# A change to a kernel

A Trainium2 kernel in raw Bass. Each change is traced through the code before it is run; then its result is given, and at the end why.

## The inputs

From the reference program:

~~~python
kernel_name = 'mk_sandwich_d1_jaxref_r8_c51f67'
~~~

The reference program's inputs, by name, type and shape:

~~~text
L0_attn_hidden_states: float32 [1, 1024, 256]
L0_attn_q_a_w: float32 [192, 256]
L0_attn_q_a_ln_w: float32 [192]
L0_attn_q_b_w: float32 [3072, 192]
L0_attn_kv_a_w: float32 [1088, 256]
L0_attn_kv_a_ln_w: float32 [64]
L0_attn_kv_b_w: float32 [4096, 64]
L0_attn_o_w: float32 [256, 2048]
L0_attn_sp_q_w: float32 [256, 256]
L0_attn_sp_k_w: float32 [256, 256]
L0_attn_sp_v_w: float32 [256, 256]
L0_attn_sp_o_w: float32 [256, 256]
L0_attn_gate_w: float32 [2, 256]
L0_attn_gate_b: float32 [2]
L0_ffn_up_kernel: float32 [256, 1024]
L0_ffn_up_bias: float32 [1024]
L0_ffn_down_kernel: float32 [1024, 256]
L0_ffn_down_bias: float32 [256]
~~~

## The kernel

This version passes the check below. Parts that the changes do not touch are left out, as marked.

~~~python
# ... lines 1 to 4 stand in the diff
F32 = mybir.dt.float32
F32R = mybir.dt.float32r
I32 = mybir.dt.int32
ALU = mybir.AluOpType
ACT = mybir.ActivationFunctionType
AX = mybir.AxisListType.X
P = 128
S, HID = 1024, 256
H, NOPE, ROPE, DV = 16, 128, 64, 128
DQ = NOPE + ROPE
QR, LAT = 192, 64
PH, PD = 16, 16
F = 1024
NT = S // P
NK = HID // P
NP = H // 2
HALF = 512
# ... lines 22 to 25 left out
def prologue(nc, a, d, g):
# ... lines 27 to 43 left out
    with ExitStack() as ctx:
        def sb(name, shape, dt=F32):
            return ctx.enter_context(nc.sbuf_tensor(name, shape, dt))
        def sem(name):
            return ctx.enter_context(nc.semaphore(name))
        bank = [ctx.enter_context(nc.psum_tensor(f"a_bank{i}", [P, HALF], F32)) for i in range(8)]
        xn = sb("xn", [P, NT, HID])
        xT = sb("xT", [P, NK, S])
# ... lines 52 to 55 left out
        kpe_nat = sb("kpe_nat", [P, NP, HID])
        wqn = sb("wqn", [P, H, QR])
        wpe = sb("wpe", [P, NP, 256])
# ... lines 59 to 61 left out
        kpT = sb("kpT", [P, NK, S])
        aq = [sb("aq0", [P, NP, 256]), sb("aq1", [P, NP, 256])]
        split_hi = sb("split_hi", [P, S], F32R)
        split_lo = sb("split_lo", [P, S], F32R)
        m1 = sb("m1", [P, NT, W1])
        cT = sb("cT", [P, S])
# ... lines 68 to 104 left out
        def evacuated(eng, n):
            for s, flag in ((ev_act, True), (ev_dve, False)):
                count = sum(b == flag for b in by_act[:n + 1])
                if count:
                    eng.wait_ge(s, count)
        block = ctx.enter_context(nc.Block())
        @block.sync
        def _(sp):
# ... lines 113 to 125 left out
            for h in range(2):
                rows = heads[NOPE:DQ].rearrange("d (n two) r -> d n two r", two=2)[:, :, h, :]
                at = slice(64 * h, 64 * h + 64)
                sp.dma_start(wpe[at, :, 0:QR], rows).then_inc(s_wq, 16)
                sp.dma_start(wpe[at, :, QR:256], rows[:, :, P:QR]).then_inc(s_wq, 16)
# ... lines 131 to 135 left out
            sp.dma_start(g["cos"][:, :], a["rope"][0]).then_inc(s_const, 16)
            sp.dma_start(g["sin"][:, :], a["rope"][1]).then_inc(s_const, 16)
            stage = d["wst"].rearrange("n p (c j) -> p n c j", j=P)
            def store_weights(c):
                sp.wait_ge(wsplit_hi, c + 1)
                sp.wait_ge(wsplit_lo, c + 1)
                for lo, t in enumerate((split_hi, split_lo)):
                    if c < 2:
                        sp.dma_start(stage[:, :, 8 + 2 * c + lo, :],
                                     t[:, :].bitcast(F32).rearrange("p (n j) -> p n j", j=P)).then_inc(wstored, 16)
                    else:
                        kind, q = (c - 2) // 2, (c - 2) % 2
                        v = t[:, :].bitcast(F32).rearrange("p (n b j) -> p n b j", b=2, j=P)
                        for b in range(2):
                            sp.dma_start(stage[:, 4 * q:4 * q + 4, 4 * b + 2 * kind + lo, :],
# ... lines 151 to 153 left out
            for i in range(8):
                w, m, h = jobs[first_spqk + i][1:]
                sp.wait_ge(ev_dve, sum(not b for b in by_act[:first_spqk + i + 1]))
                for lo, t in enumerate((sp_hi, sp_lo)):
                    sp.dma_start(d["spqk"][w, lo, m * P:(m + 1) * P, h * HALF:(h + 1) * HALF],
# ... lines 159 to 169 left out
        def _(pool):
            pool.memset(g["mhalf"][:, :], -0.5).then_inc(pool_own, 1)
            pool.wait_ge(stat, 2 * NT)
            pool.tensor_scalar(rstd[:, :], mv[:, :, 1], 1e-5, None, ALU.add).then_inc(pool_own, 1)
# ... lines 174 to 176 left out
            pool.tensor_scalar(rms[:, :, :], ssq[:, :, :], 1e-6, None, ALU.add).then_inc(pool_own, 1)
# ... lines 178 to 181 left out
        def _(pe):
            def transposes(n, blocks):
                at = 0
# ... lines 185 to 190 left out
            for n, job in enumerate(jobs):
# ... lines 192 to 245 left out
                elif kind in ("qm0T", "qm1T"):
                    r = slice(0, P) if kind == "qm0T" else slice(P, 256)
                    pe.wait_ge(norm_ready, 1)
                    transposes(n, [m1[:, 4 * job[1] + j, r] for j in range(4)])
                elif kind == "cT":
# ... lines 251 to 276 left out
        def hi_of(n):
# ... lines 278 to 280 left out
            cols = slice(job[1] * HALF, (job[1] + 1) * HALF)
            return (g["qm0h"] if job[0] == "qm0T" else g["qm1"])[:, cols]
# ... lines 283 to 286 left out
        def _(act):
            def weight_hi(c):
# ... lines 289 to 291 left out
                act.activation(split_hi[:, :], chunks[c], ACT.Copy).then_inc(wsplit_hi, 1)
            for n, job in enumerate(jobs):
                if job[0] in split:
# ... lines 295 to 298 left out
                    act.activation(hi_of(n), bank[n % 8][:, :], ACT.Copy).then_inc(hi_ready, 1)
                elif by_act[n]:
                    act.wait_ge(pe_job, n + 1)
                    act.activation(*plain(n), ACT.Copy).then_inc(ev_act, 1)
                if n == last("xT") + 2:
                    evacuated(act, last("xT"))
                    act.activation(g["xh"][:, :, :], xT[:, :, :], ACT.Copy).then_inc(hi_ready, 1)
# ... lines 306 to 323 left out
            for b in range(4):
                rows = slice(64, P) if b % 2 == 0 else slice(0, 64)
                act.activation(g["kh"][rows, b, :], cT[rows, :], ACT.Copy).then_inc(hi_ready, 1)
            act.activation(g["sel"][0:64, :], g["sel_f"][0:64, :], ACT.Copy).then_inc(hi_ready, 1)
        @block.vector
        def _(dve):
# ... lines 330 to 335 left out
            def weight_lo(c):
                dve.wait_ge(wsplit_hi, c + 1)
                dve.tensor_tensor(split_lo[:, :], chunks[c], split_hi[:, :].bitcast(F32),
                                  ALU.subtract).then_inc(wsplit_lo, 1)
# ... lines 340 to 347 left out
            for t in range(NT):
                dve.tensor_scalar(xn[:, t, :], xn[:, t, :], mv[:, t, 0:1], rstd[:, t:t + 1],
                                  ALU.subtract, ALU.mult).then_inc(xn_ready, 1)
            for n, job in enumerate(jobs):
                kind = job[0]
                if kind in split:
                    his[0] += 1
                    dve.wait_ge(hi_ready, 1 + his[0])
                    src, hi = bank[n % 8], hi_of(n)
                    if kind == "spqk":
                        lo = sp_lo[:, (n - first_spqk) % 2, :]
                        dve.tensor_tensor(lo, src[:, :], hi.bitcast(F32), ALU.subtract).then_inc(ev_dve, 1)
                    elif kind == "qm0T":
                        lo = g["qm0l"][:, job[1] * HALF:(job[1] + 1) * HALF]
                        dve.tensor_tensor(lo, src[:, :], hi.bitcast(F32), ALU.subtract).then_inc(ev_dve, 1)
                    else:
                        dve.tensor_tensor(hi[64:P, :], src[64:P, :], hi[64:P, :].bitcast(F32),
                                          ALU.subtract).then_inc(ev_dve, 1)
                elif not by_act[n]:
                    dve.wait_ge(pe_job, n + 1)
                    dve.tensor_copy(*plain(n)).then_inc(ev_dve, 1)
                if n == last("xT") + 4:
                    dve.wait_ge(hi_ready, 1)
                    link(dve.tensor_tensor(g["xl"][:, :, :], xT[:, :, :], g["xh"][:, :, :].bitcast(F32), ALU.subtract))
                if n == last("kpT") + 2:
                    dve.wait_ge(rms_ready, 1)
                    dve.wait_ge(s_ln, 48)
                    for t in range(NT):
                        for r in (0, 64):
                            ins = dve.scalar_tensor_tensor(cdup[:, t, r:r + 64], m1[:, t, QR:QR + LAT],
                                                           rms[:, 1, t:t + 1], lnkv[:, :], ALU.mult, ALU.mult)
                    link(ins)
                    for t in range(NT):
                        ins = dve.scalar_tensor_tensor(m1[:, t, 0:QR], m1[:, t, 0:QR], rms[:, 0, t:t + 1],
                                                       lnq[:, :], ALU.mult, ALU.mult)
                    link(ins)
                    link(dve.tensor_copy(m1[:, :, QR:256], m1[:, :, P:QR]))
                    dve.tensor_tensor(gl[:, :, :], m1[:, :, 256:258],
                                      gate_b[:, :].unsqueeze(1).broadcast_to((P, NT, 2)), ALU.add).then_inc(norm_ready, 1)
                    dve.wait_ge(norm_ready, 1)
                    link(dve.tensor_reduce(gmax[:, :], gl[:, :, :], AX, ALU.max))
                    dve.tensor_tensor(gl[:, :, :], gl[:, :, :], gmax[:, :].unsqueeze(2).broadcast_to((P, NT, 2)),
                                      ALU.subtract).then_inc(logits, 1)
# ... lines 391 to 397 left out
            link(dve.tensor_reduce(gsum[:, :], gl[:, :, :], AX, ALU.add))
            link(dve.reciprocal(gsum[:, :], gsum[:, :]))
            link(dve.tensor_tensor(gates[:, :, :], gl[:, :, :], gsum[:, :].unsqueeze(2).broadcast_to((P, NT, 2)),
                                   ALU.mult))
            for b in range(4):
                dve.wait_ge(hi_ready, 2 + his[0] + b)
                rows = slice(64, P) if b % 2 == 0 else slice(0, 64)
# ... lines 405 to 445 stand in the diff
    NS = 16
    slots = range(NP + 2)
    xs = [x_steps(v) for v in slots]
    x_index = {}
    for v in slots:
# ... lines 451 to 456 stand in the diff
        def ps(name):
            return ctx.enter_context(nc.psum_tensor(name, [P, HALF], F32))
        def sem(name):
            return ctx.enter_context(nc.semaphore(name))
        st = [ps(f"st{i}") for i in range(4)]
        xb = [ps(f"xb{i}") for i in range(2)]
        pvm = ps("pvm")
        pvp = ps("pvp")
        kh, kl = g["kh"], g["kl"]
# ... lines 466 to 472 stand in the diff
        ep = sb("ep", [P, 8, HALF])
        acc = sb("acc", [P, 2, HALF])
        pq = sb("pq", [P, 2, 2, HALF], F32R)
        pk = sb("pk", [P, 2, 2, S], F32R)
        vp = sb("vp", [P, 2, NT, 4, 32])
        ones = sb("ones", [P, 64])
        mr = sb("mr", [64, S], F32R)
        mrp = sb("mrp", [4, HALF], F32R)
        m2 = sb("m2", [P, 2, 2, 4, 2])
        ms = sb("ms", [P, 2, 4, 2])
# ... lines 483 to 495 stand in the diff
        pvp_done = sem("pvp_done")
        added = sem("added")
        raw_ready = sem("raw_ready")
        lat_hi = sem("lat_hi")
        cos_done = sem("cos_done")
        turned = [sem(f"turned{i}") for i in range(2)]
        sin_done = sem("sin_done")
        roped = sem("roped")
        rope_hi = sem("rope_hi")
        rope_lo = sem("rope_lo")
        mm_part = sem("mm_part")
# ... lines 507 to 524 stand in the diff
        def x_bank(v, tile):
# ... lines 526 to 536 stand in the diff
                quad, half, b = v // 2, v % 2, v % 2
                for w, to, cols in ((0, pq, slice(half * HALF, (half + 1) * HALF)), (1, pk, slice(0, S))):
                    for j in range(2):
                        for slot in range(3):
                            lo = int(slot == (2 if w == 0 else 1))
                            src = d["spqk"][w, lo, 64 * quad:64 * quad + 64, cols].rearrange(
                                "(t j p) n -> j p t n", j=2, p=PD)[j]
                            at = 64 * j + PD * slot
                            sp.dma_start(to[at:at + PD, b, :, :].bitcast(F32), src).then_inc(stack_in[v % 2], 16)
            def load_vp(v):
                src = d["vp"].rearrange("p (t n e) -> p t n e", t=NT, e=PD)[:, :, 4 * (v // 2):4 * (v // 2) + 4, :]
                for t in range(NT):
                    sp.dma_start(vp[:, v % 2, t, :, 0:PD], src[:, t]).then_inc(vp_in[v % 2], 16)
            def load_weights(v):
                sp.dma_start(wst[:, v % 2, :, :].rearrange("p c j -> p (c j)").bitcast(F32), d["wst"][v]).then_inc(wst_in[v % 2], 16)
            def turn(v, u):
                n = 4 * v + u
                sp.wait_ge(raw_ready, 6 * v + UNIT[u][-1] + 1)
                if n >= 2:
# ... lines 556 to 562 stand in the diff
                if v < NP:
                    if v >= 2:
                        sp.wait_ge(st_ready, 64 * (v - 1))
                    load_stacks(v)
                    if v + 1 < NP:
                        if v >= 1:
                            x_wait(sp, v - 1, ("P", 5))
                        load_weights(v + 1)
                    turn(v, 0)
                if v >= 2:
                    sp.wait_ge(ctx_ready, 2 * (v - 2) + 2)
                    sp.dma_start(d["ctx"][v - 2, :, HALF:S], rec[:, :]).then_inc(ctx_stored, 16)
                if v < NP:
# ... lines 576 to 592 stand in the diff
                                     mrp[hh:hh + 1, :].bitcast(F32)).then_inc(mrow_in, 16)
            sp.wait_ge(ctx_stored, 16 * 2 * NP)
            sp.wait_ge(pat_stored, 16 * NP)
        @block.gpsimd
        def _(pool):
            pool.memset(vp[:, :, :, :, PD:32], 1.0).then_inc(init, 1)
            pool.memset(ones[:, :], 1.0).then_inc(init, 1)
            def turn_sin(v, u):
                n = 4 * v + u
# ... lines 602 to 607 stand in the diff
                    pool.wait_ge(e_ready, 64 * it + 4 * (NT * q + kt) + 2 * h + 1)
                    if kt == 1:
                        if q == 1:
                            x_wait(pool, it + 1, ("S", 0))
                        elif it >= 1:
                            x_wait(pool, it + 1, ("S", 1))
                        first = em[:, (j - 2) % 8, :]
                    else:
                        pool.wait_ge(added, adds(it, q, kt - 1, h))
                        first = acc[:, h, :]
# ... lines 618 to 625 stand in the diff
        def _(act):
            def produce(v, i):
# ... lines 628 to 645 stand in the diff
                act.wait_ge(roped, n + 1)
                for h in range(2):
                    rows = slice(64 * h, 64 * h + 64)
                    to = (qh if u < 2 else kh)[rows, 2 * (v % 2) + h, half]
                    act.activation(to, rc[rows, n % 2, :], ACT.Copy).then_inc(rope_hi, 1)
            for v in slots:
                it = v - 1
                for s in range(NS):
                    if s == 1 and v >= 2 or s == 9 and 1 <= v <= NP:
# ... lines 655 to 658 left out
                        act.activation(ctxr[:, :], pvm[:, :], ACT.Copy).then_inc(ctx_out, 1)
                    if s == 2 and v >= 2:
                        act.wait_ge(pvp_done, NT * (v - 1))
# ... lines 662 to 667 stand in the diff
                            j = 32 * it + 2 * s + x // 2
                            act.wait_ge(st_ready, n + 1)
                            if j >= 8:
                                if x % 2 == 0:
                                    act.wait_ge(pvm_done, j - 7)
                                    o = j - 8
                                    act.wait_ge(added, adds(o // 32, o % 32 // 16, o % 16 // 2, o % 2))
                                else:
                                    act.wait_ge(pvp_done, (j - 8) // 4 + 1)
                            if x % 2 == 0:
                                act.activation(em[:, j % 8, :], st[n % 4][:, :], ACT.Exp,
                                               scale=MAIN_SCALE).then_inc(e_ready, 1)
# ... lines 680 to 688 stand in the diff
        def _(dve):
            dve.memset(pk[:, :, :, :].bitcast(F32), -1.0).then_inc(init, 1)
            dve.memset(pq[:, :, :, :].bitcast(F32), 0.0).then_inc(init, 1)
            def produce(v, i):
                tile, n = x_bank(v, ("P", i)), 6 * v + i
                u = next(u for u in range(4) if i in UNIT[u])
                half = slice((u % 2) * HALF, (u % 2 + 1) * HALF)
                un = 4 * v + u
                if un >= 2:
                    dve.wait_ge(rope_lo, 2 * (un - 1))
                if i < 4:
                    h = i % 2
                    pe_rows = slice(64 * h, 64 * h + 64)
                    lat_rows = slice(64 - 64 * h, P - 64 * h)
                    dve.wait_ge(raw_ready, n + 1)
                    dve.tensor_tensor(rc[pe_rows, un % 2, :], tile[pe_rows, :], g["cos"][pe_rows, half],
                                      ALU.mult).then_inc(cos_done, 1)
# ... lines 706 to 794 stand in the diff
            def passes(out, pairs, sem_):
                for n, (w, x) in enumerate(pairs):
                    mm = pe.matmul(out, w, x, start=(n == 0), stop=(n == len(pairs) - 1))
                mm.then_inc(sem_, 1)
            def main_scores(it, s, h):
                n = 64 * it + 4 * s + 2 * h
                q, kt, b = s // NT, s % NT, 2 * (it % 2) + h
                if n >= 4:
                    pe.wait_ge(e_ready, n - 3)
                keys, queries = slice(kt * P, (kt + 1) * P), slice(q * HALF, (q + 1) * HALF)
                at = 32 * (it % 2)
                passes(st[n % 4][:, :], [
                    (kh[:, b, keys], qh[:, b, queries]), (kh[:, b, keys], ql[:, b, queries]),
                    (kl[:, b, keys], qh[:, b, queries]), (sel[at:at + 2, h * P:(h + 1) * P], mr[at:at + 2, queries]),
                ], st_ready)
            def pattern_scores(it, s, x):
                n = 64 * it + 4 * s + 2 * x + 1
                if n >= 4:
                    pe.wait_ge(e_ready, n - 3)
                hh, kt = 2 * (s % 2) + x, s // 2
                rows = slice(64 * x, 64 * x + 3 * PD + 1)
                passes(st[n % 4][:, :], [(pk[rows, it % 2, hh // 2, kt * P:(kt + 1) * P],
                                          pq[rows, it % 2, hh // 2, :])], st_ready)
            def main_values(it, s):
                q, kt = s // NT, s % NT
                if kt == 0 and (it or q):
                    pe.wait_ge(ctx_out, 2 * it + q)
                for h in range(2):
                    pe.wait_ge(e_ready, 64 * it + 4 * s + 2 * h + 1)
                    pe.matmul(pvm[64 * h:64 * h + 64, :], cdup[:, kt, 0:LAT], em[:, (2 * s + h) % 8, :],
                              start=(kt == 0), stop=(kt == NT - 1)).then_inc(pvm_done, 1)
            def pattern_values(it, kt):
                if kt == 0:
                    pe.wait_ge(vp_in[it % 2], 16 * NT * (it // 2 + 1))
                    if it:
                        pe.wait_ge(pat_out, it)
                pe.wait_ge(e_ready, 64 * it + 4 * (2 * kt + 1) + 4)
                for hh in range(4):
                    mm = pe.matmul(pvp[32 * hh:32 * hh + 32, :], vp[:, it % 2, kt, hh, :], ep[:, (4 * kt + hh) % 8, :],
                                   start=(kt == 0), stop=(kt == NT - 1))
                mm.then_inc(pvp_done, 1)
            def x_tile(v, tile):
                kind, i = tile
# ... lines 838 to 844 stand in the diff
                    w = [wst[:, b, c, :] for c in range(NW)]
                    if i < 4:
                        half = slice((i // 2) * HALF, (i // 2 + 1) * HALF)
                        o = 4 * (i % 2)
                        qm0h, qm0l, qm1 = g["qm0h"][:, half], g["qm0l"][:, half], g["qm1"]
                        passes(out[:, :], [(w[o], qm0h), (w[o + 1], qm0h), (w[o], qm0l), (w[o + 2], qm1[:, half]),
                                           (w[o + 3][0:64, :], qm1[0:64, half])], x_ready)
                    else:
                        half = slice((i - 4) * HALF, (i - 3) * HALF)
                        pairs = []
                        for k in range(NK):
                            xh, xl = g["xh"][:, k, half], g["xl"][:, k, half]
                            pairs += [(w[8 + 2 * k], xh), (w[9 + 2 * k], xh), (w[8 + 2 * k], xl)]
                        passes(out[:, :], pairs, x_ready)
                elif kind == "pm":
                    if i == 0:
                        pe.wait_ge(stack_in[v % 2], 16 * NSTACK * (v // 2 + 1))
                    hh, kt, t = i % 4, i // 4 % 2, i // 8
                    rows = slice(64 * (hh % 2), 64 * (hh % 2) + 3 * PD)
                    passes(out[:, :], [(pq[rows, b, hh // 2, t * P:(t + 1) * P],
                                        pk[rows, b, hh // 2, kt * HALF:(kt + 1) * HALF])], x_ready)
                elif kind == "mm":
                    if i == 0:
# ... lines 868 to 873 stand in the diff
                    pair = v - 1 if i else v
                    pe.wait_ge(mm_ready, 2 * pair + i + 1)
                    for t in range(4):
                        mm = pe.matmul(out[0:2, t * P:(t + 1) * P], ms[:, i, t, :], ident[:, :], start=True, stop=True)
                    mm.then_inc(x_ready, 1)
                elif kind == "pT":
# ... lines 880 to 884 left out
                elif kind == "S":
                    it = v - 2 if i else v - 1
                    for h in range(2):
                        pe.wait_ge(added, adds(it, i, NT - 1, h))
                        mm = pe.matmul(out[64 * h:64 * h + 64, :], ones[:, :], acc[:, h, :], start=True, stop=True)
                    mm.then_inc(x_ready, 1)
# ... lines 891 to 906 stand in the diff
                            pattern_values(it, (s - 3) // 2)
                    if v >= 2:
                        if s == 0:
# ... lines 910 to 916 stand in the diff
    jobs = [("oT", j) for j in range(8)] + [("spoT", j) for j in range(2)]
    jobs += [("vo", j) for j in range(4)]
    jobs += [("o", t) for t in range(NT)]
# ... lines 920 to 927 left out
    with ExitStack() as ctx:
        def sb(name, shape, dt=F32):
            return ctx.enter_context(nc.sbuf_tensor(name, shape, dt))
        def sem(name):
            return ctx.enter_context(nc.semaphore(name))
        bank = [ctx.enter_context(nc.psum_tensor(f"c_bank{i}", [P, HALF], F32)) for i in range(8)]
        ctx_all = sb("ctx_all", [P, NP, S])
        pat_all = sb("pat_all", [P, 4, S])
# ... lines 936 to 940 left out
        vo = sb("vo", [P, NP, HID])
# ... lines 942 to 949 left out
        x2h = sb("x2h", [P, NK, S], F32R)
        x2l = sb("x2l", [P, NK, S], F32R)
# ... lines 952 to 986 left out
        def evacuated(eng, n):
            for s, flag in ((ev_act, True), (ev_dve, False)):
                count = sum(b == flag for b in by_act[:n + 1])
                if count:
                    eng.wait_ge(s, count)
        block = ctx.enter_context(nc.Block())
        @block.sync
        def _(sp):
# ... lines 995 to 1003 left out
            for n in range(NP):
# ... lines 1005 to 1017 left out
        def _(pool):
            pool.memset(spo_nat[:, :, :, :, :], 0.0).then_inc(zeroed, 1)
            for n, (kind, t) in enumerate(order):
                pool.wait_ge(var_ready, n + 1)
                pool.tensor_scalar(rstd[:, kind, t:t + 1], mv[:, kind, t, 1:2], 1e-5, None, ALU.add).then_inc(pool_own, 1)
# ... lines 1023 to 1026 left out
        def _(pe):
            def transposes(n, blocks):
                for j, src in enumerate(blocks):
                    mm = pe.transpose(bank[n % 8][:, j * P:(j + 1) * P], src, ident[:, :])
                mm.then_inc(pe_job, 1)
            for n, job in enumerate(jobs):
# ... lines 1033 to 1039 left out
                elif kind == "spoT":
# ... lines 1041 to 1043 left out
                elif kind == "vo":
# ... lines 1045 to 1051 left out
                elif kind == "o":
                    t = slice(job[1] * P, (job[1] + 1) * P)
                    evacuated(pe, last("vo"))
                    pe.wait_ge(ctx_in, 256)
                    for j in range(NP):
                        pe.matmul(o[:, 0:HID], ctx_all[:, j, t], vo[:, j, :], start=(j == 0), stop=(j == NP - 1))
# ... lines 1058 to 1060 left out
                elif kind == "xT":
# ... lines 1062 to 1064 left out
                elif kind == "up":
                    q, m = job[1:]
                    half = slice(q * HALF, (q + 1) * HALF)
                    pe.wait_ge(quant, 1)
                    evacuated(pe, index[("xT", 1, q)])
                    for i, (k, x) in enumerate([(k, x) for k in range(NK) for x in (x2h, x2l)]):
                        mm = pe.matmul(o[:, :], wup[:, k, m * P:(m + 1) * P], x[:, k, half], start=(i == 0), stop=(i == 3))
                    mm.then_inc(pe_job, 1)
                elif kind == "down":
# ... lines 1074 to 1084 left out
        def _(act):
            ups = 0
            for n, job in enumerate(jobs):
                kind, o = job[0], bank[n % 8]
                if not by_act[n]:
                    if kind == "xT":
                        k, q = job[1:]
                        act.wait_ge(pe_job, n + 1)
                        act.activation(x2h[:, k, q * HALF:(q + 1) * HALF], o[:, :], ACT.Copy).then_inc(x2_hi, 1)
                    continue
                act.wait_ge(pe_job, n + 1)
                if kind == "oT":
                    act.activation(oT[:, 2 * job[1]:2 * job[1] + 2, :].rearrange("p h n -> p (h n)"), o[:, :],
                                   ACT.Copy).then_inc(ev_act, 1)
                elif kind == "spoT":
                    act.activation(spoT[:, 2 * job[1]:2 * job[1] + 2, :].rearrange("p h n -> p (h n)"), o[:, :],
                                   ACT.Copy).then_inc(ev_act, 1)
                elif kind == "vo":
                    act.activation(vo[:, 2 * job[1]:2 * job[1] + 2, :].rearrange("p h n -> p (h n)"), o[:, :],
                                   ACT.Copy).then_inc(ev_act, 1)
# ... lines 1105 to 1121 left out
        def _(dve):
            count = [0]
            def link(ins):
                count[0] += 1
                ins.then_inc(own, 1)
                dve.wait_ge(own, count[0])
            def quantize(natural, result, loaded, done):
                dve.wait_ge(loaded, 16)
                link(dve.transpose(wcode[:, :], natural))
                if done is not None:
                    dve.engine_nop().then_inc(done, 1)
# ... lines 1133 to 1167 left out
            dve.engine_nop().then_inc(dn_free, 1)
            for t in range(NT):
# ... lines 1170 to 1175 left out
                dve.scalar_tensor_tensor(y[:, t % 2, :], o[:, 0:HID], gates[:, t, 0:1], y[:, t % 2, :],
                                         ALU.mult, ALU.add).then_inc(ev_dve, 1)
# ... lines 1178 to 1183 left out
            for q in range(2):
                for k in range(NK):
                    n = index[("xT", k, q)]
                    half = slice(q * HALF, (q + 1) * HALF)
                    dve.wait_ge(x2_hi, 2 * q + k + 1)
                    dve.tensor_tensor(x2l[:, k, half], bank[n % 8][:, :], x2h[:, k, half].bitcast(F32),
                                      ALU.subtract).then_inc(ev_dve, 1)
            blocks, spread = quantize(wtmp[:, :], wdn, dn_in, None)
            codes(wdn[:, :, :].rearrange("p k n -> p (k n)"), blocks, spread, wtmp[:, :])
            for q in range(2):
                for m in range(8):
                    i = 8 * q + m
                    dve.wait_ge(h_full, i + 1)
                    dve.wait_ge(ev_act, sum(by_act[:index[("up", q, m)] + 1]))
                    dve.tensor_tensor(hlo[:, m, :], hf[:, m % 2, :], hhi[:, m, :].bitcast(F32),
                                      ALU.subtract).then_inc(h_lo, 1)
                for j in (2 * q, 2 * q + 1):
# ... lines 1201 to 1210 left out
                    for t in range(2):
# ... lines 1212 to 1214 left out
                        dve.tensor_tensor(x2[:, tt, :], res[:, tt, :], y[:, t, :], ALU.add).then_inc(y_ready, 1)
# ... lines 1216 to 1225 left out
        return nc.dram_tensor(name, shape, dt, kind="Internal").ap()
# ... lines 1227 to 1234 left out
        def sb(name, shape, dt=F32):
            return ctx.enter_context(nc.sbuf_tensor(name, shape, dt))
# ... lines 1237 to 1251 left out
def constants():
# ... lines 1253 to 1261 left out
    rope = np.stack([np.concatenate([c] * 4), np.concatenate([-s, s] * 2)]).astype(f32)
# ... lines 1263 to 1280 left out
~~~

## The check

Each version is built for the chip and then run in the instruction-level simulator with its race detector on. The run must end, and the outputs must be finite and agree with the reference within bounds. A version can fail by a data race, a semaphore race, a deadlock, NaN or inf, wrong values, a read of memory that it has not written, or a refusal by the build. The simulator fills memory that was never written with NaN and refuses most reads of bytes that still belong to an earlier tile. The race detector takes semaphore waits and drains, with what follows from them, as order. Queue order serves between TensorE's matmuls and transposes, except in the row-tile case below; on another engine it does not order a compute instruction's write after an earlier compute instruction's read, whatever the distance. It also counts as data races, when nothing orders them, two engines on one PSUM bank and 32-partition quadrant, reads included; two matmuls from different row tiles of one tiling mode into one bank and quadrant; and two Pool instructions in which different Q7 cores both read or both write the same 16 partitions, the cores being counted from each operand's start partition. A wait on an engine's compute instruction covers its earlier compute instructions. Most reads of SBUF or PSUM bytes last written under another tensor's name are refused, padding included.

## Change 1, to the kernel above

~~~diff
--- before.py
+++ after.py
@@ -1,4 +1,5 @@
 from contextlib import ExitStack
+from itertools import islice
 import numpy as np
 import concourse.bass as bass
 from concourse import mybir
@@ -405,41 +406,44 @@
                 ins = dve.tensor_tensor(g["kl"][rows, b, :], cT[rows, :], g["kh"][rows, b, :].bitcast(F32), ALU.subtract)
             link(ins)
 X_STEPS = [
-    [("P", 0)],
-    [("mT", 1), ("S", 1), ("P", 1)],
-    [("P", 2)] + [("pm",)] * 2,
-    [("P", 3)] + [("pm",)] * 2,
-    [("P", 4)] + [("pm",)] * 3,
-    [("pm",)] * 5,
-    [("P", 5)] + [("pm",)] * 4,
-    [("pm",)] * 5,
-    [("pm",)] * 6,
-    [("S", 0)] + [("pm",)] * 5,
-    [("pT", 0), ("pT", 1)] + [("mm",)] * 5,
-    [("mm",)] * 6,
-    [("mm",)] * 6,
-    [("mT", 0)] + [("mm",)] * 5,
-    [("mm",)] * 5,
-    [("mm",)] * 5,
+    [("mm", 3), ("P", 0)],
+    [("S", 1), ("mm", 3), ("P", 1)],
+    [("mm", 3), ("P", 2)],
+    [("mm", 3), ("P", 3)],
+    [("pm", 3), ("P", 4)],
+    [("pm", 3), ("P", 5)],
+    [("mT", 1), ("pm", 4)],
+    [("pm", 5)],
+    [("pm", 5)],
+    [("S", 0), ("pm", 4)],
+    [("pm", 4)],
+    [("pm", 4)],
+    [("pT", 0), ("pT", 1), ("mm", 4)],
+    [("mm", 6)],
+    [("mm", 6)],
+    [("mT", 0), ("mm", 4)],
 ]
+MM_LATE = 20
+BY_ACT = ("mT", "pT", "S")
 def x_steps(v):
-    count = {"pm": 0, "mm": 0}
+    count = {"pm": 0, "mm": MM_LATE}
     steps = []
     for tiles in X_STEPS:
         step = []
-        for tile in tiles:
-            if tile[0] in count:
-                tile = (tile[0], count[tile[0]])
-                count[tile[0]] += 1
-            here = v <= NP - 1
-            if tile == ("mT", 1):
-                here = 1 <= v <= NP
-            elif tile == ("S", 0):
-                here = 1 <= v <= NP
-            elif tile == ("S", 1):
-                here = v >= 2
-            if here:
-                step.append(tile)
+        for kind, n in tiles:
+            numbers = [n]
+            if kind in count:
+                numbers = [(count[kind] + i) % 32 for i in range(n)]
+                count[kind] += n
+            for i in numbers:
+                if (kind, i) == ("mT", 1) or kind == "mm" and i >= MM_LATE:
+                    here = 1 <= v <= NP
+                elif kind == "S":
+                    here = v >= 2 if i else 1 <= v <= NP
+                else:
+                    here = v < NP
+                if here:
+                    step.append((kind, i))
         steps.append(step)
     return steps
 def attention(nc, a, d, g):
@@ -451,6 +455,7 @@
         for step in xs[v]:
             for tile in step:
                 x_index[(v, *tile)] = len(x_index)
+    x_tiles = [(t[0], t[1:]) for t in x_index]
     with ExitStack() as ctx:
         def sb(name, shape, dt=F32):
             return ctx.enter_context(nc.sbuf_tensor(name, shape, dt))
@@ -466,7 +471,7 @@
         qh = sb("qh", [P, 4, S], F32R)
         ql = sb("ql", [P, 4, S], F32R)
         wst = sb("wst", [P, 2, NW, P], F32R)
-        raw = sb("raw", [P, HALF])
+        raw = sb("raw", [P, 2, HALF])
         rot = sb("rot", [P, 2, HALF])
         rc = sb("rc", [P, 2, HALF])
         em = sb("em", [P, 8, HALF])
@@ -483,13 +488,15 @@
         m2p = sb("m2p", [P, 4, 4, 2])
         msp = sb("msp", [P, 4, 4])
         ctxr = sb("ctxr", [P, HALF])
+        sums = sb("sums", [P, HALF])
         rec = sb("rec", [P, HALF])
         pvr = sb("pvr", [P, HALF])
         prec = sb("prec", [P, HALF])
         ident, sel, cdup = g["ident"], g["sel"], g["cdup"]
         init = sem("init")
         x_ready = sem("x_ready")
-        x_free = sem("x_free")
+        x_dve = sem("x_dve")
+        x_act = sem("x_act")
         st_ready = sem("st_ready")
         e_ready = sem("e_ready")
         pvm_done = sem("pvm_done")
@@ -507,18 +514,16 @@
         mm_ready = sem("mm_ready")
         pm_part = sem("pm_part")
         pm_ready = sem("pm_ready")
-        mr_ready = sem("mr_ready")
-        mrp_ready = sem("mrp_ready")
         mrow_in = sem("mrow_in")
         wst_in = [sem(f"wst_in{i}") for i in range(2)]
         stack_in = [sem(f"stack_in{i}") for i in range(2)]
         vp_in = [sem(f"vp_in{i}") for i in range(2)]
         ctx_out = sem("ctx_out")
-        rec_ready = sem("rec_ready")
+        rec_part = sem("rec_part")
         ctx_ready = sem("ctx_ready")
         ctx_stored = sem("ctx_stored")
         pat_out = sem("pat_out")
-        pat_own = sem("pat_own")
+        pat_part = sem("pat_part")
         pat_ready = sem("pat_ready")
         pat_stored = sem("pat_stored")
         block = ctx.enter_context(nc.Block())
@@ -526,11 +531,15 @@
             return xb[x_index[(v, *tile)] % 2]
         def x_wait(eng, v, tile):
             eng.wait_ge(x_ready, x_index[(v, *tile)] + 1)
+        def x_emptied(eng, v, tile):
+            kind = tile[0] in BY_ACT
+            n = sum((t[1] in BY_ACT) == kind and i <= x_index[(v, *tile)] for t, i in x_index.items())
+            eng.wait_ge(x_act if kind else x_dve, n)
         def adds(it, q, kt, h):
             return 28 * it + 14 * q + 2 * (max(kt, 1) - 1) + h + 1
         NSTACK = 12
         UNIT = [(0, 1), (2, 3), (4,), (5,)]
-        FIN = {2: 0, 4: 1, 5: 2, 7: 3}
+        FIN = {3: 0, 5: 1, 6: 2, 7: 3}
         @block.sync
         def _(sp):
             def load_stacks(v):
@@ -556,7 +565,7 @@
                     sp.wait_ge(roped, n - 1)
                 for b in range(4):
                     o = b ^ 1
-                    sp.dma_start(rot[32 * b:32 * b + 32, n % 2, :], raw[32 * o:32 * o + 32, :]).then_inc(turned[n % 2], 16)
+                    sp.dma_start(rot[32 * b:32 * b + 32, n % 2, :], raw[32 * o:32 * o + 32, n % 2, :]).then_inc(turned[n % 2], 16)
             sp.wait_ge(init, 4)
             load_weights(0)
             for v in slots:
@@ -576,17 +585,18 @@
                     if v >= 2:
                         sp.wait_ge(pvp_done, NT * (v - 1))
                     load_vp(v)
+                    turn(v, 1)
                 if v >= 2:
                     sp.wait_ge(pat_ready, v - 1)
                     sp.dma_start(d["pat"][v - 2], prec[:, :]).then_inc(pat_stored, 16)
                 if v < NP:
-                    for u in (1, 2, 3):
+                    for u in (2, 3):
                         turn(v, u)
                 if 1 <= v <= NP:
                     sp.wait_ge(ctx_ready, 2 * (v - 1) + 1)
                     sp.dma_start(d["ctx"][v - 1, :, 0:HALF], rec[:, :]).then_inc(ctx_stored, 16)
                 if v < NP:
-                    sp.wait_ge(mrp_ready, 2 * v + 2)
+                    x_emptied(sp, v, ("pT", 1))
                     for hh in range(4):
                         at = 64 * (hh % 2) + 3 * PD
                         sp.dma_start(pq[at:at + 1, v % 2, hh // 2, :].bitcast(F32),
@@ -602,6 +612,28 @@
                 half = slice((u % 2) * HALF, (u % 2 + 1) * HALF)
                 pool.wait_ge(turned[n % 2], 64 * (n // 2 + 1))
                 pool.tensor_tensor(rot[:, n % 2, :], rot[:, n % 2, :], g["sin"][:, half], ALU.mult).then_inc(sin_done, 1)
+            def rope(v, u):
+                n = 4 * v + u
+                pool.wait_ge(sin_done, n + 1)
+                if u < 2:
+                    pool.wait_ge(cos_done, 4 * v + 2 * u + 2)
+                else:
+                    x_emptied(pool, v, ("P", UNIT[u][0]))
+                pool.tensor_tensor(rc[:, n % 2, :], rc[:, n % 2, :], rot[:, n % 2, :], ALU.add).then_inc(roped, 1)
+            def rope_lo_of(v, u, s):
+                n = 4 * v + u
+                if v:
+                    it, t = (v - 1, s - 1)
+                    pool.wait_ge(added, adds(it, t // NT, t % NT, 1))
+                half = slice((u % 2) * HALF, (u % 2 + 1) * HALF)
+                hi, lo = (qh, ql) if u < 2 else (kh, kl)
+                for h in range(2):
+                    rows = slice(64 * h, 64 * h + 64)
+                    pool.wait_ge(rope_hi, 2 * n + h + 1)
+                    pool.tensor_tensor(lo[rows, 2 * (v % 2) + h, half], rc[rows, n % 2, :],
+                                       hi[rows, 2 * (v % 2) + h, half].bitcast(F32),
+                                       ALU.subtract).then_inc(rope_lo, 1)
+                pool.wait_ge(rope_lo, 2 * n + 2)
             def add(it, q, kt):
                 for h in range(2):
                     j = 2 * (NT * q + kt) + h
@@ -618,8 +650,11 @@
                     pool.tensor_tensor(acc[:, h, :], first, em[:, j % 8, :], ALU.add).then_inc(added, 1)
             for v in slots:
                 for s in range(NS):
+                    if v < NP and s - 1 in FIN:
+                        rope_lo_of(v, FIN[s - 1], s)
                     if v < NP and s in FIN:
                         turn_sin(v, FIN[s])
+                        rope(v, FIN[s])
                     if 1 <= v <= NP and s % NT:
                         add(v - 1, s // NT, s % NT)
         @block.scalar
@@ -628,18 +663,38 @@
                 tile, n = x_bank(v, ("P", i)), 6 * v + i
                 x_wait(act, v, ("P", i))
                 u = next(u for u in range(4) if i in UNIT[u])
-                if i == UNIT[u][0] and 4 * v + u:
-                    before = 4 * v + u - 1
-                    act.wait_ge(turned[before % 2], 64 * (before // 2 + 1))
+                un = 4 * v + u
+                if i == UNIT[u][0] and un >= 2:
+                    act.wait_ge(turned[un % 2], 64 * (un // 2))
                 if i < 4:
                     h, half = i % 2, slice((i // 2) * HALF, (i // 2 + 1) * HALF)
                     pe_rows = slice(64 * h, 64 * h + 64)
                     lat_rows = slice(64 - 64 * h, P - 64 * h)
-                    act.activation(raw[pe_rows, :], tile[pe_rows, :], ACT.Copy).then_inc(raw_ready, 1)
+                    act.activation(raw[pe_rows, un % 2, :], tile[pe_rows, :], ACT.Copy).then_inc(raw_ready, 1)
                     act.activation(qh[lat_rows, 2 * (v % 2) + h, half], tile[lat_rows, :],
                                    ACT.Copy).then_inc(lat_hi, 1)
                 else:
-                    act.activation(raw[:, :], tile[:, :], ACT.Copy).then_inc(raw_ready, 1)
+                    act.activation(raw[:, un % 2, :], tile[:, :], ACT.Copy).then_inc(raw_ready, 1)
+            def x_tile(v, tile):
+                kind, i = tile
+                if kind == "P":
+                    produce(v, i)
+                if kind not in BY_ACT:
+                    return
+                x_wait(act, v, tile)
+                src = x_bank(v, tile)
+                if kind == "mT":
+                    at = 32 * ((v - i) % 2)
+                    act.activation(mr[at:at + 2, i * HALF:(i + 1) * HALF], src[0:2, :], ACT.Copy).then_inc(x_act, 1)
+                elif kind == "pT":
+                    if v:
+                        act.wait_ge(mrow_in, 64 * v)
+                    act.activation(mrp[:, 256 * i:256 * i + 256], src[0:4, 0:256], ACT.Copy).then_inc(x_act, 1)
+                elif kind == "S":
+                    n = 2 * (v - 2) + 1 if i else 2 * (v - 1)
+                    if n:
+                        act.wait_ge(rec_part, 4 * n)
+                    act.activation(sums[:, :], src[:, :], ACT.Copy).then_inc(x_act, 1)
             def rope_hi_of(v, u):
                 n = 4 * v + u
                 half = slice((u % 2) * HALF, (u % 2 + 1) * HALF)
@@ -662,6 +717,7 @@
                         if v > 2:
                             act.wait_ge(pat_ready, v - 2)
                         act.activation(pvr[:, :], pvp[:, :], ACT.Copy).then_inc(pat_out, 1)
+                    tiles = iter(xs[v][s])
                     if 0 <= it < NP:
                         for x in range(4):
                             n = 64 * it + 4 * s + x
@@ -680,9 +736,10 @@
                             else:
                                 act.activation(ep[:, j % 8, :], st[n % 4][:, :], ACT.Exp,
                                                scale=PAT_SCALE).then_inc(e_ready, 1)
-                    for tile in xs[v][s]:
-                        if tile[0] == "P":
-                            produce(v, tile[1])
+                            for tile in islice(tiles, 1):
+                                x_tile(v, tile)
+                    for tile in tiles:
+                        x_tile(v, tile)
                     if v < NP and s in FIN:
                         rope_hi_of(v, FIN[s])
         @block.vector
@@ -706,89 +763,74 @@
                     dve.wait_ge(lat_hi, 4 * v + i + 1)
                     dve.tensor_tensor(ql[lat_rows, 2 * (v % 2) + h, half], tile[lat_rows, :],
                                       qh[lat_rows, 2 * (v % 2) + h, half].bitcast(F32),
-                                      ALU.subtract).then_inc(x_free, 1)
+                                      ALU.subtract).then_inc(x_dve, 1)
                 else:
                     dve.wait_ge(raw_ready, n + 1)
-                    dve.tensor_tensor(rc[:, un % 2, :], tile[:, :], g["cos"][:, half], ALU.mult).then_inc(x_free, 1)
-            def rope(v, u):
-                n = 4 * v + u
-                dve.wait_ge(sin_done, n + 1)
-                if u < 2:
-                    dve.wait_ge(cos_done, 4 * v + 2 * u + 2)
-                else:
-                    dve.wait_ge(x_free, x_index[(v, "P", UNIT[u][0])] + 1)
-                dve.tensor_tensor(rc[:, n % 2, :], rc[:, n % 2, :], rot[:, n % 2, :], ALU.add).then_inc(roped, 1)
-            def rope_lo_of(v, u):
-                n = 4 * v + u
-                half = slice((u % 2) * HALF, (u % 2 + 1) * HALF)
-                hi, lo = (qh, ql) if u < 2 else (kh, kl)
-                for h in range(2):
-                    rows = slice(64 * h, 64 * h + 64)
-                    dve.wait_ge(rope_hi, 2 * n + h + 1)
-                    dve.tensor_tensor(lo[rows, 2 * (v % 2) + h, half], rc[rows, n % 2, :],
-                                      hi[rows, 2 * (v % 2) + h, half].bitcast(F32),
-                                      ALU.subtract).then_inc(rope_lo, 1)
+                    dve.tensor_tensor(rc[:, un % 2, :], tile[:, :], g["cos"][:, half], ALU.mult).then_inc(x_dve, 1)
             def x_tile(v, tile):
                 kind, i = tile
                 if kind == "P":
                     produce(v, i)
+                if kind not in ("pm", "mm"):
                     return
                 x_wait(dve, v, tile)
                 src = x_bank(v, tile)
                 if kind == "pm":
                     dve.tensor_reduce(m2p[:, i // 8, i % 4, i // 4 % 2:i // 4 % 2 + 1], src[:, :], AX,
-                                      ALU.max).then_inc(x_free, 1)
+                                      ALU.max).then_inc(x_dve, 1)
                     if i == 31:
-                        dve.wait_ge(x_free, x_index[(v, *tile)] + 1)
+                        x_emptied(dve, v, tile)
                         if v:
                             x_wait(dve, v - 1, ("pT", 1))
                         dve.tensor_reduce(msp[:, :, :], m2p[:, :, :, :], AX, ALU.max).then_inc(pm_ready, 1)
                 elif kind == "mm":
                     q, h, t, kt = i // 16, i // 8 % 2, i // 2 % 4, i % 2
-                    dve.tensor_reduce(m2[:, q, h, t, kt:kt + 1], src[:, :], AX, ALU.max).then_inc(x_free, 1)
+                    dve.tensor_reduce(m2[:, q, h, t, kt:kt + 1], src[:, :], AX, ALU.max).then_inc(x_dve, 1)
                     if i % 16 == 15:
-                        dve.wait_ge(x_free, x_index[(v, *tile)] + 1)
+                        x_emptied(dve, v, tile)
                         dve.tensor_reduce(ms[:, q, :, :].rearrange("p t h -> p h t"), m2[:, q, :, :, :], AX,
                                           ALU.max).then_inc(mm_ready, 1)
-                elif kind == "mT":
-                    pair = v - 1 if i else v
-                    at = 32 * (pair % 2)
-                    dve.tensor_copy(mr[at:at + 2, i * HALF:(i + 1) * HALF], src[0:2, :]).then_inc(x_free, 1)
-                elif kind == "pT":
-                    if v:
-                        dve.wait_ge(mrow_in, 64 * v)
-                    dve.tensor_copy(mrp[:, 256 * i:256 * i + 256], src[0:4, 0:256]).then_inc(mrp_ready, 1)
-                    dve.wait_ge(mrp_ready, 2 * v + i + 1)
-                    dve.engine_nop().then_inc(x_free, 1)
-                elif kind == "S":
-                    n = 2 * (v - 2) + 1 if i else 2 * (v - 1)
+            QUARTER = HALF // 4
+            def main_reciprocal(v, i, j):
+                n = 2 * (v - 2) + 1 if i else 2 * (v - 1)
+                cols = slice(j * QUARTER, (j + 1) * QUARTER)
+                if j == 0:
+                    x_emptied(dve, v, ("S", i))
                     if n:
                         dve.wait_ge(ctx_stored, 16 * n)
-                    dve.reciprocal(rec[:, :], src[:, :]).then_inc(x_free, 1)
-                    dve.wait_ge(x_free, x_index[(v, *tile)] + 1)
+                dve.reciprocal(rec[:, cols], sums[:, cols]).then_inc(rec_part, 1)
+                if j == 3:
+                    dve.wait_ge(rec_part, 4 * (n + 1))
                     dve.wait_ge(ctx_out, n + 1)
                     dve.tensor_tensor(rec[:, :], ctxr[:, :], rec[:, :], ALU.mult).then_inc(ctx_ready, 1)
-            def pattern_out(v):
-                it = v - 2
-                dve.wait_ge(pat_out, it + 1)
-                if it:
-                    dve.wait_ge(pat_stored, 16 * it)
-                dve.stream_shuffle(prec[:, :], pvr[:, :], [i | 16 for i in range(32)]).then_inc(pat_own, 1)
-                dve.wait_ge(pat_own, 2 * it + 1)
-                dve.reciprocal(prec[:, :], prec[:, :]).then_inc(pat_own, 1)
-                dve.wait_ge(pat_own, 2 * it + 2)
-                dve.tensor_tensor(prec[:, :], pvr[:, :], prec[:, :], ALU.mult).then_inc(pat_ready, 1)
+            def pattern_reciprocal(it, j):
+                cols = slice(j * QUARTER, (j + 1) * QUARTER)
+                if j == 0:
+                    dve.wait_ge(pat_out, it + 1)
+                    if it:
+                        dve.wait_ge(pat_stored, 16 * it)
+                    dve.stream_shuffle(prec[:, :], pvr[:, :], [i | 16 for i in range(32)]).then_inc(pat_part, 1)
+                    dve.wait_ge(pat_part, 5 * it + 1)
+                dve.reciprocal(prec[:, cols], prec[:, cols]).then_inc(pat_part, 1)
+                if j == 3:
+                    dve.wait_ge(pat_part, 5 * it + 5)
+                    dve.tensor_tensor(prec[:, :], pvr[:, :], prec[:, :], ALU.mult).then_inc(pat_ready, 1)
+            def between(v, s, j):
+                if v >= 2 and s in (2, 3):
+                    main_reciprocal(v, 1, 2 * (s - 2) + j)
+                if v >= 2 and s in (4, 5):
+                    pattern_reciprocal(v - 2, 2 * (s - 4) + j)
+                if 1 <= v <= NP and s in (10, 11):
+                    main_reciprocal(v, 0, 2 * (s - 10) + j)
             for v in slots:
                 for s in range(NS):
-                    for tile in xs[v][s]:
+                    tiles = iter(xs[v][s])
+                    for j in range(2):
+                        for tile in islice(tiles, 2):
+                            x_tile(v, tile)
+                        between(v, s, j)
+                    for tile in tiles:
                         x_tile(v, tile)
-                    if v < NP:
-                        if s - 1 in FIN:
-                            rope_lo_of(v, FIN[s - 1])
-                        if s in FIN:
-                            rope(v, FIN[s])
-                    if s == 3 and v >= 2:
-                        pattern_out(v)
         @block.tensor
         def _(pe):
             pe.wait_ge(init, 4)
@@ -838,7 +880,7 @@
                 n = x_index[(v, *tile)]
                 out, b = xb[n % 2], v % 2
                 if n >= 2:
-                    pe.wait_ge(x_free, n - 1)
+                    x_emptied(pe, *x_tiles[n - 2])
                 if kind == "P":
                     if i == 0:
                         pe.wait_ge(wst_in[v % 2], 16 * (v // 2 + 1))
@@ -868,6 +910,7 @@
                         pe.wait_ge(rope_hi, 8 * (v + 1))
                     q, h, t, kt = i // 16, i // 8 % 2, i // 2 % 4, i % 2
                     at = (4 * q + t) * P
+                    b = (v - (i >= MM_LATE)) % 2
                     passes(out[:, :], [(qh[:, 2 * b + h, at:at + P],
                                         kh[:, 2 * b + h, kt * HALF:(kt + 1) * HALF])], x_ready)
                 elif kind == "mT":
@@ -891,16 +934,19 @@
             for v in slots:
                 it = v - 1
                 for s in range(NS):
+                    tiles = iter(xs[v][s])
                     if 0 <= it < NP:
                         if s == 0:
                             pe.wait_ge(rope_lo, 8 * (it + 1))
-                            pe.wait_ge(x_free, x_index[(it, "mT", 0)] + 1)
+                            x_emptied(pe, it, ("mT", 0))
                             pe.wait_ge(mrow_in, 64 * (it + 1))
                         if s == NT:
-                            pe.wait_ge(x_free, x_index[(v, "mT", 1)] + 1)
+                            x_emptied(pe, v, ("mT", 1))
                         for x in range(2):
-                            main_scores(it, s, x)
-                            pattern_scores(it, s, x)
+                            for scores in (main_scores, pattern_scores):
+                                scores(it, s, x)
+                                for tile in islice(tiles, 1):
+                                    x_tile(v, tile)
                         if s:
                             main_values(it, s - 1)
                         if s >= 3 and s % 2:
@@ -910,7 +956,7 @@
                             main_values(v - 2, NS - 1)
                         if s == 1:
                             pattern_values(v - 2, NT - 1)
-                    for tile in xs[v][s]:
+                    for tile in tiles:
                         x_tile(v, tile)
 def epilogue(nc, a, d, g, out):
     order = [(kind, t) for t in range(NT) for kind in range(2)] + [(2, t) for t in range(NT)]
~~~

### Trace

1. Hunks in order.
 - `islice` is imported. `X_STEPS` and `x_steps` are rewritten, with `MM_LATE = 20`, so mm tiles 20 to 31 of a pair run one slot later.
 - `x_tiles` is added. `raw` doubles to two halves and `sums` is new.
 - `x_free` splits into `x_dve` and `x_act`, and `rec_part` and `pat_part` are new. `x_emptied` is added and FIN becomes {3, 5, 6, 7}.
 - SP: `turn` reads `raw[.., n % 2]`, `turn(v, 1)` moves ahead of the `pat_ready` wait, and the mrow DMAs wait on `x_emptied`.
 - Pool takes over `rope` and `rope_lo_of`.
 - ACT takes mT, pT and S, interleaved with the exps.
 - DVE: both reciprocals are cut into quarters.
 - PE: tiles are interleaved with scores, and late mm uses `b = (v - 1) % 2`.

2. Tile counts. pm: 3+3+4+5+5+4+4+4 = 32. mm early: 4+6+6+4 = 20, numbers 0 to 19; late: 4×3 = 12, numbers 20 to 31. Late tiles exist for 1 <= v <= NP, so pair NP-1 finishes in slot NP. mm 15 falls in step 14 and `("mT", 0)` in step 15; mm 31 falls in step 3 and `("mT", 1)` in step 6. `mm_ready` reaches 2v+1, then 2v+2, which matches `2 * pair + i + 1`.

3. Does a late mm read overwritten keys? In slot v it reads qh/kh half (v-1)%2, while ACT writes half v%2. That half is rewritten only in slot v+1, after `x_wait(act, v, ("P", i))`, whose PE tile stands behind these matmuls. m2 for q=1 is rewritten in step 15 after an x_ready that follows mT 1, which waited on `mm_ready`. Both are ordered.

4. `x_emptied` arithmetic. `x_dve` gets one increment per P, pm and mm tile (`ql` subtract, cos product for i >= 4, reduces); `x_act` gets one per mT, pT and S. All three engines walk `xs[v][s]` in order, islice included, so counts follow x_index. PE at tile n waits for the class of `x_tiles[n - 2]`, the same `xb` bank. For P, the DVE step waits on `lat_hi` or `raw_ready`, so ACT's read is covered too. No bank sees two engines on one quadrant unordered.

5. `raw[.., un % 2]`: ACT waits `turned[un % 2] >= 64 * (un // 2)`. un=2 needs 64, unit 0's four DMAs; un=5 needs 128 on `turned[1]`, units 1 and 3; un=4 needs 128 on `turned[0]`, units 0 and 2. Each is the previous reader of that half. Unit un's own DMAs start only after `raw_ready`, so nothing else meets the wait.

6. Pool cores. `rope_lo_of` with h=1 starts at partition 64, so cores 0 to 3 serve partitions 64-127, where full-width Pool instructions use cores 4 to 7. Is each neighbour ordered? Before it, v >= 1: `added` for step s-1, h=1 (s=4 gives kt=3, s=8 gives kt=7) is Pool's latest instruction. At v=0 the latest is `rope` of the same unit, and `rope_hi` follows `roped` through ACT. After it: `pool.wait_ge(rope_lo, 2 * n + 2)`. The Trainium skill warns that consecutive Pool instructions are no barrier between Q7 cores; these waits supply it. h=0 uses cores 0 to 3 on their own partitions, disjoint from h=1.

7. rc and rot. Pool `rope` waits `sin_done` n+1, plus `cos_done` (4v+2 for u=0, 4v+4 for u=1) or the emptied P tile. DVE rewrites rc after `rope_lo >= 2 * (un - 1)`, both halves of unit un-2, which itself follows the ACT read through `rope_hi`. The rot DMA waits for `roped` n-1. ql/kl are written after `rope_hi`, which follows an x_ready behind the scores of pair v-2. Ordered throughout. Operands share start partitions and lie in SBUF, so Pool's lack of PSUM access is not touched. On a Pool output in F32R the Trainium skill does not say.

8. Deadlock question: DVE's P5 in step 5 needs `rope_lo` of u1, issued by Pool at the start of step 6.
 - Pool must first finish step 5: `turn_sin` u1 needs SP's `turn(v, 1)`. SP before that waits `ctx_ready` 2(v-2)+2 (DVE step 3), `pvp_done` (PE step 1) and `raw_ready` of P3. None needs P5.
 - Pool's add of step 5 needs step-5 exps, whose scores PE has issued. ACT's `rope_hi` u1 ends its step 5 after `roped` u1.
 - PE's first pm in step 6 waits for P5 to be emptied, but Pool needs nothing from PE step 6 there.
 - SP then waits `pat_ready`, issued by DVE after P5, and only afterwards `turn(v, 2)`, which Pool wants after `rope_lo_of` u1. No cycle remains. Had `turn(v, 1)` stayed behind `pat_ready`, one would.

9. Interleave on PE and ACT. Score x of step s waits for exp x of step s-1; ACT's tile x of step s waits for PE's tile x, which follows score x. Exps in step 4 need j=8: `pvm_done` 32it+1 (issued in step 1) and adds of kt 1. In step 2, ep needs `pvp_done` 8it; PE issues kt 7 in step 1. All point backward.

10. `sums` and `rec`. n runs 0, 1, 2: slot 1 S0, slot 2 S1, slot 2 S0. ACT waits `rec_part` 4n before overwriting; DVE waits for S emptied, then `ctx_stored` 16n, and after the fourth quarter `rec_part` 4(n+1) before the in-place product. At n=1 the wait is 4, from DVE step 11 of slot 1. The order on `ctxr` against ACT's copy rests on left-out lines 655 to 658. DVE still increments `ctx_ready` in n order, and earlier than those steps.

11. `prec`: the shuffle gives 5it+1, four quarters give 5it+5, and both are waited on. SP's earlier store is covered by `pat_stored` 16it. `pvr` is refilled only after `pat_ready` v-2.

12. mr, mrp. ACT writes mr for pair v-1's half 1 in step 6; PE waits on it at s == NT. mr's earlier reader, pair v-3, precedes the x_ready ACT waits on. mrp is rewritten after `mrow_in` 64v; SP's `x_emptied` of pT 1 also covers pT 0. PSUM rows 0-1 and 0-3 are written before they are read.

13. Space. Growth is 2 KiB for `raw` and 2 KiB for `sums`. Named attention buffers: qh, ql, kh, kl 64; wst 12; raw, rot, rc 12; em, ep 32; acc 4; pq, pk 24; vp 8; mr, mrp 6; five output buffers 10; about 172.6 KiB with small ones. The shared ones add about 42.5, near 215. The earlier version stood near 211 and built, so the limit lies above 208; 215 lies well under 224 KiB.

14. Forecast: no fault found. The riskiest new access is Pool's `lo[rows, ...]` at partitions 64-127, beside full-width adds. It is closed by the `added` wait before it and `pool.wait_ge(rope_lo, 2 * n + 2)` after it. What remains is the Pool F32R write and the left-out lines. The expectation is a pass.

Verdict before the run: it passes the check (chance of passing: 84 in 100).

### Result

The version passed the check.

## Why change 1 passed

A near version failed with a data race:

~~~text
RaceCondition: Serialization hazard (Pool instruction with Q7 core 0 reading SBUF partitions 64-79 then Pool instruction with Q7 core 4 reading SBUF partitions 64-79): the earlier instruction is Pool instruction #16 and engine Pool is only synchronized with Pool instructions through #14 when the current instruction issues; two Q7 cores both reading, or both writing, the same 16 SBUF partitions at the same time can corrupt data and hang the Pool engine (seen on trn2 hardware). Make the Pool engine wait for the earlier instruction's completion before it issues the current one.
Earlier instruction:
[cut]
~~~

From that version to this one:

~~~diff
--- before.py
+++ after.py
@@ -586,9 +586,10 @@
                         sp.wait_ge(pvp_done, NT * (v - 1))
                     load_vp(v)
+                    turn(v, 1)
                 if v >= 2:
                     sp.wait_ge(pat_ready, v - 1)
                     sp.dma_start(d["pat"][v - 2], prec[:, :]).then_inc(pat_stored, 16)
                 if v < NP:
-                    for u in (1, 2, 3):
+                    for u in (2, 3):
                         turn(v, u)
                 if 1 <= v <= NP:
@@ -620,6 +621,9 @@
                     x_emptied(pool, v, ("P", UNIT[u][0]))
                 pool.tensor_tensor(rc[:, n % 2, :], rc[:, n % 2, :], rot[:, n % 2, :], ALU.add).then_inc(roped, 1)
-            def rope_lo_of(v, u):
+            def rope_lo_of(v, u, s):
                 n = 4 * v + u
+                if v:
+                    it, t = (v - 1, s - 1)
+                    pool.wait_ge(added, adds(it, t // NT, t % NT, 1))
                 half = slice((u % 2) * HALF, (u % 2 + 1) * HALF)
                 hi, lo = (qh, ql) if u < 2 else (kh, kl)
@@ -630,4 +634,5 @@
                                        hi[rows, 2 * (v % 2) + h, half].bitcast(F32),
                                        ALU.subtract).then_inc(rope_lo, 1)
+                pool.wait_ge(rope_lo, 2 * n + 2)
             def add(it, q, kt):
                 for h in range(2):
@@ -646,9 +651,9 @@
             for v in slots:
                 for s in range(NS):
+                    if v < NP and s - 1 in FIN:
+                        rope_lo_of(v, FIN[s - 1], s)
                     if v < NP and s in FIN:
                         turn_sin(v, FIN[s])
                         rope(v, FIN[s])
-                    if v < NP and s - 1 in FIN:
-                        rope_lo_of(v, FIN[s - 1])
                     if 1 <= v <= NP and s % NT:
                         add(v - 1, s // NT, s % NT)
~~~

The riskiest place is the `lo` subtract that this change moves to Pool. Its h=1 half starts at partition 64, so Q7 core 0 serves partitions 64-79, which core 4 serves in every full-width Pool instruction. The checker's stated rule makes two cores reading, or both writing, those partitions a race unless a wait or a drain orders the two instructions; the Trainium skill says likewise that consecutive Pool instructions are no barrier between cores.

`pool.wait_ge(rope_lo, 2 * n + 2)` completes the subtracts before the next full-width instruction. On the other side stands `pool.wait_ge(added, adds(it, t // NT, t % NT, 1))` when `v` is nonzero; at v=0 the `rope_hi` wait covers the unit's own `rope`. Calling `rope_lo_of` first in its step keeps `rope` of the next unit from slipping between.

The near version lacks the closing wait. Its message has core 0 and then core 4 reading partitions 64-79, with #16 earlier and Pool synchronized through #14. That fits an h=1 subtract two instructions after its `rope`, which `rope_hi` covers. The pair is likely unit 0's h=1 subtract and `turn_sin` of unit 1 at v=0: that wait, `turned`, rests on raw copies and DMAs, not on `rope_lo`.

On a chip. No chip run of this version is shown, and a pass in the simulator leaves that open.

The trace in hindsight. The forecast was right. Step 6 decided it: it named the cores of the h=1 half, both neighbours, and the waits before and after; the near version's message bears out the need for the one after. Step 8's remark on `turn(v, 1)` also recounts: DVE's P5 waits for `rope_lo` of units 0 and 1 before the last pattern quarter raises `pat_ready`, so the old place would close a cycle from v=2 (not run; the near version stopped on the race). The run settles for the simulator and build the doubts on a Pool write to F32R and on space. Step 10 rested on left-out lines for `ctxr`; step 13's shared total and its limit were inferred.

To carry over. When work on a partition slice that does not start at 0 moves to Pool, count the Q7 cores from each operand's start and check that a Pool wait for the earlier instruction's completion, or an explicit drain, separates it from the full-width Pool instruction before it and the one after it.
